# A change to a kernel

A Trainium2 kernel in raw Bass. Each change is traced through the code before it is run; then its result is given, and at the end why.

## The inputs

From the reference program:

~~~python
kernel_name = 'mk_xattn_ffn_d2_seqx_r8_ec6e37'
~~~

The reference program's inputs, by name, type and shape:

~~~text
x: float32 [4, 512, 128]
ctx_1024: float32 [4, 154, 128]
mask_BxS2_if0: int32 [4, 154]
L0_xattn_Wk: float32 [128, 128]
L0_xattn_bk: float32 [128]
L0_xattn_Wv: float32 [128, 128]
L0_xattn_bv: float32 [128]
L0_xattn_Wq: float32 [128, 128]
L0_xattn_bq: float32 [128]
L0_xattn_Woff: float32 [80, 128]
L0_xattn_boff: float32 [80]
L0_xattn_Wo: float32 [128, 128]
L0_xattn_bo: float32 [128]
L0_ffn_gate_w: float32 [32, 128]
L0_ffn_w1: float32 [32, 128, 96]
L0_ffn_w3: float32 [32, 128, 96]
L0_ffn_w2: float32 [32, 96, 128]
L0_ffn_e_bias: float32 [32]
L1_xattn_Wq: float32 [16, 128, 8]
L1_xattn_bq: float32 [16, 8]
L1_xattn_Wk: float32 [16, 128, 8]
L1_xattn_bk: float32 [16, 8]
L1_xattn_Wv: float32 [16, 128, 8]
L1_xattn_bv: float32 [16, 8]
L1_xattn_gamma: float32 [128]
L1_xattn_beta: float32 [128]
L1_ffn_gate_W: float32 [8, 128]
L1_ffn_W_gate: float32 [8, 512, 128]
L1_ffn_W_up: float32 [8, 512, 128]
L1_ffn_W_down: float32 [8, 128, 512]
~~~

## The kernel

This version passes the check below. Parts that the changes do not touch are left out, as marked.

~~~python
import math
from collections import namedtuple
from contextlib import ExitStack
import concourse.bass as bass
from concourse import mybir
F32 = mybir.dt.float32
F32R = mybir.dt.float32r
BF16 = mybir.dt.bfloat16
I32 = mybir.dt.int32
U32 = mybir.dt.uint32
ALU = mybir.AluOpType
ACT = mybir.ActivationFunctionType
AX_X = mybir.AxisListType.X
P = 128
B, S, D = 4, 512, 128
M = 154
H, HD = 16, 8
NK = 5
QT = S // P
GH = 4
NG = H // GH
HK = H * NK
CW = 162
E0, I0, K0 = 32, 96, 4
E1, F1D = 8, 512
C1 = E1 * F1D // P
SINK = 20
EPS = 1e-5
EXP_FLOOR = -87.33654
NT = B * QT
TOKENS = B * S
STEPS = NG * NK
ALL_STEPS = B * STEPS
PREP_SLOTS = 17
OH_LEAD = 2
SCATTER_FIRST = 24
POST_SLOTS = {9: [9], 10: [10], 11: [11], 12: [13], 13: [14], 14: [15], 15: [16], 16: [17], 17: [19], 18: [20], 19: [21, 22],
              20: [23], 21: [24], 22: [25], 23: [26], 24: [27]}
POST_LAST = max(POST_SLOTS)
HIGH_FIRST, HIGH_PIECES, LOW_PIECES = 44, 8, 4
SLOTS_OH = 4
PT_BANK = (7, 1)
PREP_USES = ("xnT", "qT", "qhg", "off", "tab1", "tab0", "dxT")
POST_USES = ("ctxT", "y", "xnT", "lg", "rank")
T0 = K0 * TOKENS // P + E0
REGION = TOKENS + P
XS_ROWS = E0 * REGION + T0 * P
PAIRS = T0 // 2
XPAIRS, YPAIRS = 6, 3
KV_EVERY, KV_FIRST = 3, 1
KV_BANKS = (7, 5)
KV_KINDS = ("keys", "keys", "values", "tail_values")
XB0, YB0 = 12, 6
SHIFTED = (0, 1, 7, 13, 19)
SCALED = [it for it in range(1, SINK - 1) if it + 1 not in SHIFTED]
K1 = 2
CHUNKS = F1D // P
TILES = K1 * TOKENS // P + E1 - 1
PAD_ROW = K1 * TOKENS
GATHERED = [16 * K0 * B] * QT + [0] * 2
SCATTERED = [16 * K0 * NT // 2] * 2 + [0]
XBUFS, YBUFS = 6, 3
PERIOD = 3 * NG
FRONT_FIRST, BACK_LAST = -11, 25
MAX_FIRST = -4
GATHER_FIRST, ADD_FIRST = -26, -16
Q_SLOTS = {-7: 0, -5: 1, -4: 2, -2: 3}
MAX_UNITS = []
# ... lines 69 to 74 left out
MAX_BANKS = (2, 6)
N_MAX = len(MAX_UNITS)
def slots_of(r_of_batch):
    return [(b, r_of_batch - PERIOD * b) for b in range(B)]
SIDE = {}
# ... lines 80 to 82 left out
        if _q in (3, 6, 9, 12):
            SIDE["ott", _b, _q // 3 - 1] = len(SIDE)
    for _b in range(B):
        _q = _r - PERIOD * _b
        if _q == -8:
            SIDE["xn2T", _b, 0] = len(SIDE)
        if _q in Q_SLOTS:
            SIDE["q", _b, Q_SLOTS[_q]] = len(SIDE)
        if _q == 23:
            SIDE["xn3T", _b, 0] = len(SIDE)
        if _q == 25:
            SIDE["cost", _b, 0] = len(SIDE)
N_CONSTS, N_LATE = 16, 19
INDEX_STEP = 17
GAP_EXPERTS = 0
Norm = namedtuple("Norm", "st mv var log rstd")
_OUTS = [((B, S, D), "float32")]
class Steps:
    def __init__(self, eng, sem):
        self.eng, self.sem, self.n = eng, sem, 0
    def tick(self, ins):
        self.n += 1
        return ins.then_inc(self.sem, 1)
    def settle(self):
        if self.n:
            self.eng.wait_ge(self.sem, self.n)
    def link(self, ins):
        self.tick(ins)
        self.settle()
def seq_kernel(nc, a, out):
    ctx = ExitStack()
    with ctx:
        def sb(name, shape, dt=F32, where=ctx):
            return where.enter_context(nc.sbuf_tensor(name, shape, dt))
        def sem(name):
            return ctx.enter_context(nc.semaphore(name))
        PS = ctx.enter_context(nc.psum_tensor("PS", [P, 8, 512], F32))
        index = nc.dram_tensor("index", [2, HK, S], BF16).ap()
        xs = nc.dram_tensor("xs", [XS_ROWS, D], F32).ap()
        ys = nc.dram_tensor("ys", [T0 * P, D], F32).ap()
        xrows = nc.dram_tensor("xrows", [TOKENS, D], F32).ap()
        zrows = nc.dram_tensor("zrows", [PAD_ROW + TILES * P, D], F32).ap()
# ... lines 125 to 156 left out
        onesb = sb("onesb", [P, P], BF16)
        ebase = sb("ebase", [P, E0])
        cx = sb("cx", [D, B, CW])
        XR = sb("XR", [P, NT, D])
        CST = sb("CST", [P, NT, E1])
# ... lines 162 to 170 left out
        def norm(n):
            return Norm(sb("st" + n, [P, QT, 6]), sb("mv" + n, [P, QT, 2]), sb("var" + n, [P, QT]), sb("log" + n, [P, QT]),
                        sb("rstd" + n, [P, QT]))
        NA, NB, NC = norm("a"), norm("b"), norm("c")
# ... lines 175 to 245 left out
        tbelow = psb("tbelow", [P, 2, E0, E0], BF16)
# ... lines 247 to 254 left out
        asb = lambda name, shape, dt=F32: sb(name, shape, dt, a_ctx)
# ... lines 256 to 258 left out
        qhi = asb("qhi", [P, 2, S], F32R)
        qtmp = asb("qtmp", [P, 2, S])
        Ex2 = asb("Ex2", [P, S])
        ots = asb("ots", [P, S])
        nmx = asb("nmx", [P, QT, GH])
        nmh = asb("nmh", [P, QT, GH], F32R)
        rden = asb("rden", [P, QT, GH])
        att = asb("att", [P, 2, QT, D])
        xn2 = asb("xn2", [P, QT, D])
        pnT = asb("pnT", [D, S])
        xn3T = asb("xn3T", [D, S])
        xn3 = xn1
        a_ctx.close()
        top_ctx.close()
        f_ctx = ExitStack()
        fsb = lambda name, shape, dt=F32: sb(name, shape, dt, f_ctx)
        with ExitStack() as raw_ctx:
            wg1r = sb("wg1r", [D, E1 * F1D], F32, raw_ctx)
            wu1r = sb("wu1r", [D, E1 * F1D], F32, raw_ctx)
        wg1l = fsb("wg1l", [D, E1 * F1D], F32R)
        wu1l = fsb("wu1l", [D, E1 * F1D], F32R)
        wd1 = fsb("wd1", [P, E1 * F1D])
        wg1h = fsb("wg1h", [D, E1 * F1D], F32R)
        wu1h = fsb("wu1h", [D, E1 * F1D], F32R)
        sR = fsb("sR", [P, NT, E1])
        sE = fsb("sE", [P, NT, E1])
        sG = fsb("sG", [P, NT, E1])
        sQ = fsb("sQ", [P, NT, E1])
        sT = fsb("sT", [P, NT, E1])
        srow = fsb("srow", [P, 4, NT])
        scol = fsb("scol", [P, 6, E1])
        smx = fsb("smx", [E1, 1])
        onesm = fsb("onesm", [P, P])
        keepm = fsb("keepm", [P, NT, E1])
        wdesc = fsb("wdesc", [P, E1])
        rbest = fsb("rbest", [P, 2, NT])
        pick = fsb("pick", [P, K1, NT, E1])
# ... lines 296 to 341 left out
        INV_SQRT = 1.0 / math.sqrt(HD)
        def prep_use(b, use):
            return len(PREP_USES) * b + PREP_USES.index(use)
        def post_use(b, use):
            return len(POST_USES) * b + POST_USES.index(use)
        def piece(n, pieces):
            width = E0 * 2 * I0 // pieces
            return slice(n * width, (n + 1) * width)
        def steps():
            for g in range(ALL_STEPS + STEPS + POST_LAST + 1 - STEPS):
                yield g
        def parts(g):
            b, n = divmod(g, STEPS)
            preps = [(b + 1, n)] if b + 1 < B and n < PREP_SLOTS else []
            posts = [(b - d, part) for d in (2, 1) if 0 <= b - d < B for part in POST_SLOTS.get(n + STEPS * (d - 1), ())]
            return preps, posts
        @block.sync
        def _(sp):
# ... lines 360 to 379 left out
            def store_index(b):
                sp.wait_ge(s["index_ready"], b + 1)
                sp.dma_start(index[b % 2], ibf[:]).then_inc(s["index_out"], 16)
            def spread(g):
                b, n = divmod(g, STEPS)
                if n == 0:
                    sp.wait_ge(s["index_out"], 16 * (b + 1))
                if g >= SLOTS_OH:
                    sp.wait_ge(s["g_ps"], g - SLOTS_OH + 1)
                rows = index[b % 2, GH * n:GH * n + GH]
                landed = s["oh_in%d" % (g % SLOTS_OH)]
                sp.dma_start(oh[:, g % SLOTS_OH, 0:GH, :], rows.unsqueeze(0).to_broadcast([P, GH, S])).then_inc(landed, 16)
                sp.dma_start(oh[:, g % SLOTS_OH, GH, :], rows.unsqueeze(0).to_broadcast([P // GH, GH, S])).then_inc(landed, 16)
# ... lines 393 to 398 left out
            def load_tile(i):
                if i % 4 == 0:
                    _, rows4[:] = nc.values_load_multi_w_load_instructions(tabi[0:1, 0, i:i + 4], [mybir.EngineType.SP], min_val=0, max_val=XS_ROWS - P)
                sp.dma_start(x0[:, i % XB0, :], xs[bass.ds(rows4[i % 4], P)]).then_inc(s["tile_in%d" % (i % XB0 // 2)], 16)
# ... lines 403 to 410 left out
            rows4 = []
            for i in range(XB0):
                load_tile(i)
            for m in range(XPAIRS, PAIRS):
                sp.wait_ge(s["x0_ps"], m - XPAIRS + 1)
                for i in (2 * m, 2 * m + 1):
                    load_tile(i)
            def store_rows(b):
                sp.wait_ge(s["xn3_ready"], b + 1)
                if b:
                    sp.wait_ge(s["xrows_out"], 16 * b)
                sp.dma_start(xrows[b * S:(b + 1) * S].rearrange("(t p) d -> p t d", p=P), xn3[:, b % 2]).then_inc(s["xrows_out"], 16)
            for b in range(B - 1):
                store_rows(b)
            sp.wait_ge(s["ot_ps"], B * NG)
            sp.wait_ge(s["ot_ev"], B * NG)
            for e in range(E1):
                cols = slice(e * F1D, (e + 1) * F1D)
                if e == 1:
                    store_rows(B - 1)
                sp.dma_start(wg1r[:, cols], a["wg1"][:, cols]).then_inc(s["expert_in"], 16)
                sp.dma_start(wu1r[:, cols], a["wu1"][:, cols]).then_inc(s["expert_in"], 16)
                sp.dma_start(wd1[:, cols], a["wd1"][:, cols]).then_inc(s["expert_in"], 16)
            for j in range(YBUFS):
                sp.wait_ge(s["scattered%d" % j], SCATTERED[j] + 16 * len(range(j, TILES, YBUFS)))
            results = zrows[0:PAD_ROW].rearrange("(k c p) d -> p k c d", k=K1, p=P)
            for b in range(B):
                for k in range(K1):
                    sp.dma_start(zb[:, b, k], results[:, k, b * QT:(b + 1) * QT]).then_inc(s["z_in%d" % b], 16)
            for b in range(B):
                sp.wait_ge(s["x_sum"], b + 1)
                sp.dma_start(out[b:b + 1].rearrange("a (t p) d -> p (a t) d", p=P), XR[:, b * QT:(b + 1) * QT])\
                  .then_inc(s["out_in"], 16)
            sp.wait_ge(s["out_in"], 16 * B)
        @block.gpsimd
        def _(pool):
# ... lines 447 to 452 left out
            def prep(b, n):
# ... lines 454 to 459 left out
                if n == 3:
                    if b == 0:
                        pool.wait_ge(s["late_in"], 16 * N_LATE)
                        pool.tensor_copy(irowb[:], irow[:]).then_inc(s["consts_made"], 1)
                        pool.tensor_copy(upperb[:], upper[:]).then_inc(s["consts_made"], 1)
                        pool.memset(onesb[:], 1.0).then_inc(s["consts_made"], 1)
                    pool.wait_ge(s["xn0_ready"], b + 1)
                    rows = XR[:, b * QT:(b + 1) * QT]
                    pool.tensor_tensor(rows, rows, bo[:].unsqueeze(1).to_broadcast([P, QT, D]), ALU.add).then_inc(s["bias_added"], 1)
                for i, (at, ch) in enumerate(((11, 1), (13, 0))):
                    if n == at:
                        tt = T1[:, b % 2]
                        pool.wait_ge(s["tab_f"], 4 * b + 2 * i + 2)
                        c.link(pool.tensor_copy(tt[:, 0, ch], tabf[:]))
                        pool.tensor_tensor(tabr[:], tabf[:], tt[:, 0, ch], ALU.subtract).then_inc(s["tab_split"], 1)
                        pool.wait_ge(s["tab_split"], 2 * b + i + 1)
                        c.link(pool.tensor_copy(tt[:, 1, ch], tabr[:]))
                        pool.tensor_tensor(tt[:, 2, ch], tabr[:], tt[:, 1, ch], ALU.subtract).then_inc(s["tab_ready"], 1)
                        pool.wait_ge(s["tab_ready"], 2 * b + i + 1)
            def weigh_values(q):
                pool.wait_ge(s["coef_ready"], q + 1)
                pool.wait_ge(s["vv_used"], NK * (q + 1))
                w = coef[:, q % 2].rearrange("p q k s -> p q (k s)").unsqueeze(2).to_broadcast([P, QT * GH, HD, NK * 2])
                v = vv[:, q % 3].rearrange("p q c k s -> p q c (k s)")
                pool.tensor_tensor(v, v, w, ALU.mult).then_inc(s["vw_ready"], 1)
            def scatter_rows(b, t):
                pool.wait_ge(s["rows_made"], b + 1)
                for k in range(K0):
                    pool.indirect_dma_start(xs[:], bass.IndirectOffsetOnAxis(ap=row0[:, QT * b + t, k:k + 1], axis=0),
                                            xn1[:, b % 2, t, :], None).then_inc(s["scattered%d" % (b % 2)], 16)
# ... lines 490 to 508 left out
            for j in range(YB0 // 2):
                pool.wait_ge(s["tile_out%d" % j], 16 * (PAIRS // YPAIRS))
            def gather_results(b, n):
                if b:
                    pool.wait_ge(s["x2_ready"], b)
                t = n // 2
                for k in range(n % 2 * 2, n % 2 * 2 + 2):
                    pool.indirect_dma_start(yb[:, b % 2, t, k, :], None, ys[:],
                                            bass.IndirectOffsetOnAxis(ap=yrow0[:, QT * b + t, k:k + 1], axis=0))\
                        .then_inc(s["gathered%d" % t], 16)
            def add_results(b, n):
                y = yb[:, b % 2]
                if n < 2:
                    half = slice(2 * n, 2 * n + 2)
                    for t in (2 * n, 2 * n + 1):
                        pool.wait_ge(s["gathered%d" % t], 16 * K0 * (b + 1))
                    w = w0all[:, b * QT + 2 * n:b * QT + 2 * n + 2].unsqueeze(3).to_broadcast([P, 2, K0, D])
                    c.link(pool.tensor_tensor(y[:, half], y[:, half], w, ALU.mult))
                    c.link(pool.tensor_tensor(y[:, half, 0:2], y[:, half, 0:2], y[:, half, 2:4], ALU.add))
                else:
                    c.link(pool.tensor_tensor(y[:, :, 0], y[:, :, 0], y[:, :, 1], ALU.add))
                    rows = XR[:, b * QT:(b + 1) * QT]
                    pool.tensor_tensor(rows, rows, y[:, :, 0], ALU.add).then_inc(s["x2_ready"], 1)
            def add_beta(b):
                rows = XR[:, b * QT:(b + 1) * QT]
                pool.wait_ge(s["xn2_ready"], b + 1)
                pool.tensor_tensor(rows, rows, beta[:].unsqueeze(1).to_broadcast([P, QT, D]), ALU.add).then_inc(s["beta_added"], 1)
            def add_attention(b):
                rows = XR[:, b * QT:(b + 1) * QT]
                pool.wait_ge(s["att_normed"], b + 1)
                pool.tensor_tensor(att[:, b % 2], att[:, b % 2], gamma[:].unsqueeze(1).to_broadcast([P, QT, D]), ALU.mult)\
                    .then_inc(s["att_scaled"], 1)
                pool.wait_ge(s["att_scaled"], b + 1)
                pool.wait_ge(s["beta_added"], b + 1)
                pool.tensor_tensor(rows, rows, att[:, b % 2], ALU.add).then_inc(s["x3_ready"], 1)
            for n in range(2 * QT):
                gather_results(0, n)
            for r in range(PERIOD + GATHER_FIRST, PERIOD * (B - 1) + BACK_LAST + 1):
                for b in range(B):
                    q = r - PERIOD * b
                    if q == -6:
                        add_beta(b)
                    if b and 0 <= q - GATHER_FIRST < 2 * QT:
                        gather_results(b, q - GATHER_FIRST)
                    if b and 0 <= q - ADD_FIRST < 3:
                        add_results(b, q - ADD_FIRST)
                    if q == 17:
                        add_attention(b)
            for e in range(E1):
                cols = slice(e * F1D, (e + 1) * F1D)
                pool.wait_ge(s["expert_in"], 48 * E1)
                for n, (high, low, raw) in enumerate(((wg1h, wg1l, wg1r), (wu1h, wu1l, wu1r))):
                    pool.tensor_copy(high[:, cols], raw[:, cols]).then_inc(s["experts1_split"], 1)
                    pool.wait_ge(s["experts1_split"], 4 * e + 2 * n + 1)
                    pool.tensor_tensor(low[:, cols], raw[:, cols], high[:, cols].bitcast(F32), ALU.subtract)\
                        .then_inc(s["experts1_split"], 1)
            def gather(i):
                if i >= XBUFS:
                    pool.wait_ge(s["xg_ps"], i - XBUFS + 1)
                pool.indirect_dma_start(xg[:, i % XBUFS, :], None, xrows[:],
                                        bass.IndirectOffsetOnAxis(ap=tok[:, i:i + 1], axis=0)).then_inc(s["gathered%d" % (i % XBUFS)], 16)
            def scatter(i):
                pool.wait_ge(s["yo_ready"], i + 1)
                pool.indirect_dma_start(zrows[:], bass.IndirectOffsetOnAxis(ap=dst[:, i:i + 1], axis=0),
                                        yo[:, i % YBUFS, :], None).then_inc(s["scattered%d" % (i % YBUFS)], 16)
            pool.wait_ge(s["tile_table_made"], 1)
            for i in range(XBUFS):
                gather(i)
# ... lines 577 to 582 left out
        def _(act):
            logs = Steps(act, s["act_step"])
            def deviation(nrm, x, n):
                act.wait_ge(s["var" + x], n)
                logs.link(act.activation(nrm.log[:], nrm.var[:], ACT.Ln))
                act.activation(nrm.rstd[:], nrm.log[:], ACT.Exp, scale=-0.5).then_inc(s["rs" + x], 1)
            def prep(b, n):
                if n == 1:
                    deviation(NA, "0", b + 1)
                if n == 2:
                    act.wait_ge(s["prep_ps"], prep_use(b, "xnT") + 1)
                    act.wait_ge(s["tab_ready"], 2 * b)
                    act.copy(xnT[:], PS[:, 4, :]).then_inc(s["prep_read"], 1)
                if n == 4:
                    act.wait_ge(s["prep_ps"], prep_use(b, "qT") + 1)
                    act.activation(qT[:], PS[:, 4, :], ACT.Identity, bias=bcol[:, 0:1]).then_inc(s["prep_read"], 1)
# ... lines 599 to 614 left out
            def tail_one_hot(g):
                slot = g % SLOTS_OH
                tail = oh[:, slot, GH, :]
                act.wait_ge(s["oh_in%d" % slot], 32 * (g // SLOTS_OH + 1))
                logs.link(act.activation(tail, tail, ACT.Abs, bias=pcol[:, 1:2], scale=-1.0))
                act.activation(tail, tail, ACT.Relu, bias=pcol[:, 6:7], scale=-1.0).then_inc(s["oh_tail"], 1)
# ... lines 621 to 626 left out
            for g in steps():
# ... lines 628 to 651 left out
                if g >= HIGH_FIRST and (g - HIGH_FIRST) % 3 == 0 and (g - HIGH_FIRST) // 3 < HIGH_PIECES:
                    cols = piece((g - HIGH_FIRST) // 3, HIGH_PIECES)
                    act.wait_ge(s["experts0_in"], 32)
                    act.copy(w0h[:, cols], w0r[:, cols]).then_inc(s["experts0_high"], 1)
            act.wait_ge(s["filled"], 1)
            for e in range(1, E0, 2):
# ... lines 658 to 660 left out
            def high_pair(m):
                act.wait_ge(s["x0_ps"], m + 1)
                if m >= 2:
                    act.wait_ge(s["gu_ps"], m - 1)
                act.copy(x0h[:, m % 2, :], PS[:, 0, 0:2 * P]).then_inc(s["x0h_ready"], 1)
            def keys_values(b, n):
                kind = KV_KINDS[n]
                bank = PS[:, KV_BANKS[n % 2 if b else 0], :]
                if kind == "keys":
                    act.wait_ge(s["k_ps"], 2 * b + n + 1)
                    if b:
                        act.wait_ge(s["kbd_ready"], 2 * b - 1 + n)
                    for i in range(2):
                        src, bias = bank[:, i * 256:i * 256 + M], bqk1[:, 1, 2 * n + i:2 * n + i + 1]
                        act.activation(ktmps[n][:, i, :], src, ACT.Identity, bias=bias)
                        last = act.activation(khis[n][:, i, :].bitcast(F32R), src, ACT.Identity, bias=bias)
                    last.then_inc(s["k_ev"], 1)
                if kind == "values":
                    act.wait_ge(s["v_ps"], 2 * b + 1)
                    act.copy(V1[:, b], bank).then_inc(s["v_ev"], 1)
                if kind == "tail_values":
                    act.wait_ge(s["v_ps"], 2 * b + 2)
                    act.wait_ge(s["zeros_made"], 4)
                    for j in range(GH):
                        w = slice(32 * j, 32 * j + 32)
                        last = act.copy(V2d[w, b, :, w], bank[w].rearrange("p (g j c) -> p g j c", g=NG, j=GH)[:, :, j, :])
                    last.then_inc(s["v_ev"], 1)
            high_pair(0)
            for m in range(PAIRS + 3):
# ... lines 690 to 697 left out
                if 1 <= m <= PAIRS:
                    u = m - 1
                    act.wait_ge(s["hT0_ps"], u + 1)
                    if u >= 2:
                        act.wait_ge(s["y0_ps"], u - 1)
                    act.copy(hT0[:, u % 2, :], PS[0:I0, 3 + u % 2, 0:2 * P]).then_inc(s["hT0_ready"], 1)
                if m >= 3:
# ... lines 705 to 714 left out
            def query(b, g):
                u = NG * b + g
                act.wait_ge(s["side_ps"], SIDE["q", b, g] + 1)
                if u >= 2:
                    act.wait_ge(s["qf_ready"], u - 1)
                act.activation(qtmp[:, u % 2, :], PS[:, 4, :], ACT.Identity, bias=bqk1[:, 0, g:g + 1])
                act.activation(qhi[:, u % 2, :], PS[:, 4, :], ACT.Identity, bias=bqk1[:, 0, g:g + 1]).then_inc(s["side_read"], 1)
            def exponentials(b, g, part):
                u = NG * b + g
                if part == 0:
                    if u >= 1:
                        act.wait_ge(s["ot_ps"], u)
                    act.wait_ge(s["s_b"], u + 1)
                    act.activation(Ex[:, 2:4, :], PS[:, 0:2, :], ACT.Exp, scale=INV_SQRT).then_inc(s["e_b"], 1)
# ... lines 729 to 733 left out
                if part == 2:
                    act.wait_ge(s["ot_ps"], u + 1)
                    if u >= 1:
                        act.wait_ge(s["side_ps"], SIDE["ott", (u - 1) // NG, (u - 1) % NG] + 1)
# ... lines 738 to 760 left out
            for it in range(SINK):
                if it in SHIFTED:
                    act.wait_ge(s["sk_row_in"], SHIFTED.index(it) + 1)
                    act.activation(sE[:], sR[:], ACT.Exp).then_inc(s["sk_row_exp"], 1)
                if it == 0:
# ... lines 766 to 773 left out
                else:
                    act.wait_ge(s["sk_col_inv"], SCALED.index(it) + 1)
                    act.activation(scol[:, 1, :], scol[:, 4, :], ACT.Ln).then_inc(s["sk_col_ln"], 1)
            act.wait_ge(s["sk_row_in"], len(SHIFTED) + 1)
            act.activation(sE[:], sR[:], ACT.Exp).then_inc(s["sk_row_exp"], 1)
            act.preload_act_table_set("silu_and_others")
            def high_rows(i):
                act.wait_ge(s["xg_ps"], i + 1)
                if i >= 2:
                    act.wait_ge(s["upp_ps"], i - 1)
                act.copy(xgh[:, i % 2, :], PS[:, 0, 0:P]).then_inc(s["xgh_ready"], 1)
# ... lines 785 to 799 left out
        def _(dve):
            dve.wait_ge(s["consts_in"], 16 * N_CONSTS)
            dve.wait_ge(s["consts_made"], 4)
            def norm_stats(c, nrm, src, var):
                for t in range(QT):
                    last = dve.bn_stats(nrm.st[:, t, :], src[:, t, :])
                c.link(last)
                for t in range(QT):
                    last = dve.bn_aggr(nrm.mv[:, t, :], nrm.st[:, t, :])
                c.link(last)
                dve.tensor_scalar(nrm.var[:], nrm.mv[:, :, 1], EPS, None, ALU.add).then_inc(s[var], 1)
            def norm_apply(nrm, src, to, x, n):
                dve.wait_ge(s["rs" + x], n)
                for t in range(QT):
                    last = dve.tensor_scalar(to[:, t, :], src[:, t, :], nrm.mv[:, t, 0:1], nrm.rstd[:, t:t + 1], ALU.subtract, ALU.mult)
                return last
            c = Steps(dve, s["dve_step"])
            length, minus_length, rlength = len3[:, 1:2], len3[:, 2:3], len3[:, 3:4]
            def prep(b, n):
# ... lines 819 to 850 left out
                if n == 13:
# ... lines 852 to 856 left out
                    c.settle()
                    dve.tensor_tensor(dxf[:], v0[:], v1[:], ALU.subtract).then_inc(s["index_ready"], 1)
                for i, (at, use) in enumerate(((11, "tab1"), (13, "tab0"))):
                    if n == at:
# ... lines 861 to 866 left out
                        dve.wait_ge(s["tab_f"], 4 * b + 2 * i + 1)
                        dve.tensor_tensor(t4[:, :, :, 1, :], ps[:, 1], t4[:, :, :, 0, :], ALU.subtract).then_inc(s["tab_f"], 1)
                        dve.wait_ge(s["tab_f"], 4 * b + 2 * i + 2)
                        dve.sem_inc(s["prep_read"], 1)
# ... lines 871 to 884 left out
            def post(b, n):
# ... lines 886 to 892 left out
                if b == B - 1 and n in (10, 15):
                    dve.wait_ge(s["experts0_high"], HIGH_PIECES)
                    for i in range(2):
                        cols = piece((n == 15) * 2 + i, LOW_PIECES)
                        dve.tensor_tensor(w0l[:, cols], w0r[:, cols], w0h[:, cols].bitcast(F32), ALU.subtract).then_inc(s["experts0_low"], 1)
                if n == 14:
                    if b >= 2:
# ... lines 900 to 939 left out
            def products(points):
                return dve.reduce_sum(pkr[:, points].rearrange("p k s q -> p (k s q)"),
                                      pk[:, points].rearrange("p k s q c -> p (k s q) c"), AX_X)
            def weigh(q):
                d = dxg[:, (q // NG) % 2, q % NG]
                c.link(dve.tensor_tensor(sc[:], pkr[:, :, 1, :], d, ALU.mult))
                c.link(dve.tensor_tensor(sc[:], sc[:], pkr[:, :, 0, :], ALU.add))
                c.link(dve.reduce_max(sm[:, 0, :], sc[:].rearrange("p k q -> p q k"), AX_X))
                dve.tensor_tensor(sc[:], sc[:], sm[:, 0, :].unsqueeze(1).to_broadcast([P, NK, QT * GH]), ALU.subtract)\
                   .then_inc(s["sc_in"], 1)
            def weights(q):
                d = dxg[:, (q // NG) % 2, q % NG]
                dve.wait_ge(s["sc_exp"], q + 1)
                w = coef[:, q % 2].rearrange("p q k s -> p k s q")
                c.link(dve.reduce_sum(sm[:, 1, :], ee[:].rearrange("p k q -> p q k"), AX_X))
                c.link(dve.reciprocal(sm[:, 2, :], sm[:, 1, :]))
                if q >= 2:
                    dve.wait_ge(s["vw_ready"], q - 1)
                c.link(dve.tensor_tensor(w[:, :, 0, :], ee[:], sm[:, 2, :].unsqueeze(1).to_broadcast([P, NK, QT * GH]), ALU.mult))
                dve.tensor_tensor(w[:, :, 1, :], w[:, :, 0, :], d, ALU.mult).then_inc(s["coef_ready"], 1)
            def combine(q):
                b, g = divmod(q, NG)
                dve.wait_ge(s["vw_ready"], q + 1)
                if g == 0 and b:
                    dve.wait_ge(s["post_ps"], post_use(b - 1, "ctxT") + 1)
                dve.reduce_sum(ctok[:, :, g * GH * HD:(g + 1) * GH * HD],
                               vv[:, q % 3].rearrange("p (t j) c k s -> p t (j c) (k s)", t=QT), AX_X).then_inc(s["comb_done"], 1)
            for n in range(PREP_SLOTS):
                prep(0, n)
            def one_hot(g):
                slot = g % SLOTS_OH
                dve.wait_ge(s["oh_in%d" % slot], 32 * (g // SLOTS_OH + 1))
                main = oh[:, slot, 0:GH, :]
                dve.tensor_scalar(main, main, pcol[:, 0:1], None, ALU.is_equal).then_inc(s["oh_main"], 1)
# ... lines 974 to 1026 left out
            def result_rows(n):
                part = slice(n % 2 * (NT * K0 // 2), (n % 2 + 1) * (NT * K0 // 2))
                shape = [P, NT * K0 // 2, E0]
                if n // 2 == 0:
                    c.link(dve.tensor_tensor(tsel[:, part], ids[:, part].unsqueeze(2).to_broadcast(shape),
                                             irow[:, 0:E0].unsqueeze(1).to_broadcast(shape), ALU.is_equal))
                if n // 2 == 1:
                    c.link(dve.tensor_tensor(tsel[:, part], tsel[:, part], skip.unsqueeze(1).to_broadcast(shape), ALU.mult))
                if n // 2 == 2:
                    c.link(dve.reduce_sum(ids[:, part], tsel[:, part], AX_X))
                if n == 5:
                    dve.tensor_tensor(yrow0[:].rearrange("p t k -> p (t k)"), back, ids, ALU.subtract).then_inc(s["yrows_made"], 1)
            def low_pair(m):
                dve.wait_ge(s["x0h_ready"], m + 1)
                if m >= 2:
                    dve.wait_ge(s["gu_ps"], m - 1)
                dve.tensor_tensor(x0l[:, m % 2, :], PS[:, 0, 0:2 * P], x0h[:, m % 2, :].bitcast(F32), ALU.subtract).then_inc(s["x0l_ready"], 1)
            def split_keys(b, n):
                dve.wait_ge(s["k_ev"], 2 * b + n + 1)
                if b == 0 and n == 0:
                    dve.wait_ge(s["zeros_made"], 4)
                gs_ = slice(2 * n, 2 * n + 2)
                for j in range(GH):
                    w = slice(32 * j, 32 * j + 32)
                    dve.scalar_tensor_tensor(out=Kbd[w, b, gs_, j, 0:M], in0=khis[n][w], scalar=pcol[w, 4:5],
                                             in1=ktmps[n][w], op0=ALU.mult, op1=ALU.add)
                    last = dve.scalar_tensor_tensor(out=Kb2[w, b, gs_, 32 * j:32 * j + M - P], in0=khis[n][w, :, P:M],
                                                    scalar=pcol[w, 4:5], in1=ktmps[n][w, :, P:M], op0=ALU.mult, op1=ALU.add)
                last.then_inc(s["kbd_ready"], 1)
# ... lines 1056 to 1076 left out
            for t in range(QT):
# ... lines 1078 to 1081 left out
                for k in range(K0):
                    last = dve.scalar_tensor_tensor(out=XR[:, t, :], in0=yb[:, 0, t, k, :], scalar=w0all[:, t, k:k + 1],
                                                    in1=XR[:, t, :], op0=ALU.mult, op1=ALU.add)
                    if t < QT - 1 or k < K0 - 1:
                        c.link(last)
            last.then_inc(s["x2_ready"], 1)
            def maxima(b, j):
                for n, (kind, g, t) in enumerate(MAX_UNITS):
# ... lines 1090 to 1100 left out
                    if t == QT - 1:
# ... lines 1102 to 1105 left out
                        dve.scalar_tensor_tensor(out=nm[:, :, :, 25], in0=nmx[:], scalar=-1.0, in1=nmh[:].bitcast(F32),
                                                 op0=ALU.mult, op1=ALU.subtract).then_inc(s["nm_ready"], 1)
                        dve.wait_ge(s["nm_ready"], NG * b + g + 1)
            def split_query(b, g):
                u = NG * b + g
                dve.wait_ge(s["side_read"], SIDE["q", b, g] + 1)
                if b >= 2:
                    dve.wait_ge(s["s_a"], NG * (b - 2) + g + 1)
                dve.scalar_tensor_tensor(out=qf[:, b % 2, g, :], in0=qhi[:, u % 2, :].bitcast(F32), scalar=pcol[:, 3:4],
                                         in1=qtmp[:, u % 2, :], op0=ALU.mult, op1=ALU.add).then_inc(s["qf_ready"], 1)
            def outputs(b, g):
                dve.wait_ge(s["side_ps"], SIDE["ott", b, g] + 1)
                if g == 0 and b >= 2:
                    dve.wait_ge(s["x3_ready"], b - 1)
                pt = PS[:, 4, :].rearrange("p (t j c) -> p t j c", t=QT, j=GH)
                c.link(dve.reciprocal(rden[:], pt[:, :, :, HD]))
                av = att[:, b % 2, :, g * GH * HD:(g + 1) * GH * HD].rearrange("p t (j c) -> p t j c", j=GH)
                for t in range(QT):
                    last = dve.tensor_tensor(av[:, t], pt[:, t, :, 0:HD], rden[:, t, :].unsqueeze(2).to_broadcast([P, GH, HD]), ALU.mult)
                last.then_inc(s["side_read"], 1)
            for r in range(FRONT_FIRST, PERIOD * (B - 1) + BACK_LAST + 1):
# ... lines 1127 to 1136 left out
                for b in range(B):
                    q = r - PERIOD * b
                    rows = XR[:, b * QT:(b + 1) * QT]
                    if q == -11:
                        dve.wait_ge(s["x2_ready"], b + 1)
                        norm_stats(c, NA, rows, "var2")
                    if q == -9:
# ... lines 1144 to 1154 left out
                    if q == 22:
                        if b >= 2:
                            dve.wait_ge(s["xrows_out"], 16 * (b - 1))
                        norm_apply(NC, rows, xn3[:, b % 2], "3", b + 1).then_inc(s["xn3_ready"], 1)
                    if q == 25:
                        dve.wait_ge(s["side_ps"], SIDE["cost", b, 0] + 1)
                        dve.tensor_scalar(CST[:, b * QT:(b + 1) * QT, :], PS[:, 4, 0:QT * E1].rearrange("p (t e) -> p t e", t=QT),
                                          -20.0, None, ALU.mult).then_inc(s["side_read"], 1)
            dve.wait_ge(s["side_read"], len(SIDE))
            dve.memset(onesm[:], 1.0).then_inc(s["sk_ones"], 1)
            c.tick(dve.memset(scol[:, 2:4, :], 0.0))
# ... lines 1166 to 1174 left out
            for it in range(SINK):
                if it in SHIFTED:
# ... lines 1177 to 1179 left out
                    c.link(dve.reduce_max(m, sR[:], AX_X))
                    dve.tensor_tensor(sR[:], sR[:], over_experts(m), ALU.subtract).then_inc(s["sk_row_in"], 1)
                    if it:
                        c.link(dve.tensor_tensor(v, v, logsum, ALU.add))
                    dve.wait_ge(s["sk_row_in"], SHIFTED.index(it) + 1)
                    if it == 0:
                        dve.reduce_max(scol[:, 0, :], sR[:].rearrange("p t e -> p e t"), AX_X).then_inc(s["sk_part_max"], 1)
                        dve.wait_ge(s["sk_turned"], 1)
                        dve.reduce_max(smx[:], PS[0:E1, 0, 0:P], AX_X).then_inc(s["sk_col_max"], 1)
                    dve.wait_ge(s["sk_row_exp"], SHIFTED.index(it) + 1)
                c.link(dve.reduce_sum(rowsum, sE[:], AX_X))
                if it == SINK - 1:
                    dve.sem_inc(s["sk_row_sum"], 1)
                c.link(dve.reciprocal(srow[:, 3, :], rowsum))
                if it == 0:
                    dve.wait_ge(s["sk_col_spread"], 1)
                    dve.tensor_tensor(sQ[:], sR[:], over_tokens(PS[:, 0, P:P + E1]), ALU.subtract).then_inc(s["sk_col_in"], 1)
                    c.link(dve.tensor_tensor(v, v, PS[:, 0, P:P + E1], ALU.add))
                    c.link(dve.tensor_tensor(sT[:], CST[:], over_tokens(v), ALU.subtract))
# ... lines 1199 to 1208 left out
                if it in SCALED:
                    dve.wait_ge(s["sk_col_sum"], it + 1)
                    dve.reciprocal(inverse, totals).then_inc(s["sk_col_inv"], 1)
                    dve.wait_ge(s["sk_col_inv"], SCALED.index(it) + 1)
                    c.link(dve.tensor_tensor(sE[:], sE[:], over_tokens(inverse), ALU.mult))
            dve.wait_ge(s["sk_row_ln"], 1)
# ... lines 1215 to 1218 left out
            c.link(dve.tensor_scalar(keepm[:], sR[:], EXP_FLOOR, None, ALU.is_ge))
            dve.wait_ge(s["sk_row_exp"], len(SHIFTED) + 1)
            c.link(dve.tensor_tensor(sE[:], sE[:], keepm[:], ALU.mult))
            left, desc = sE, wdesc[:].unsqueeze(1).to_broadcast([P, NT, E1])
# ... lines 1223 to 1279 left out
            def low_rows(i):
                dve.wait_ge(s["xgh_ready"], i + 1)
                if i >= 2:
                    dve.wait_ge(s["upp_ps"], i - 1)
                dve.tensor_tensor(xgl[:, i % 2, :], PS[:, 0, 0:P], xgh[:, i % 2, :].bitcast(F32), ALU.subtract).then_inc(s["xgl_ready"], 1)
            low_rows(0)
            for i in range(TILES + 2):
# ... lines 1287 to 1310 left out
        def _(pe):
            pe.wait_ge(s["consts_in"], 16 * N_CONSTS)
            def prep_free(b, use):
                u = prep_use(b, use)
                if u:
                    pe.wait_ge(s["prep_read"], u)
# ... lines 1317 to 1408 left out
            def turn_samples(m):
                pe.wait_ge(s["g_ev"], m + 1)
                if m >= 2:
                    pe.wait_ge(s["vv_used"], m - 1)
                for t in range(QT):
                    last = pe.transpose(PS[:, PT_BANK[m % 2], t * P:(t + 1) * P], gs[:, m % 2, t * P:(t + 1) * P], ident[:])
                last.then_inc(s["pt_ps"], 1)
# ... lines 1416 to 1434 left out
            def turn_pair(m):
                if m >= 1:
                    pe.wait_ge(s["x0l_ready"], m)
                pe.wait_ge(s["tile_in%d" % (m % XPAIRS)], 32 * (m // XPAIRS + 1))
                for i in (2 * m, 2 * m + 1):
                    last = pe.transpose(PS[:, 0, (i % 2) * P:(i % 2 + 1) * P], x0[:, i % XB0, :], ident[:])
                last.then_inc(s["x0_ps"], 1)
            def keys_values(b, n):
                kind = KV_KINDS[n]
                bank = PS[:, KV_BANKS[n % 2 if b else 0], :]
                if kind == "keys":
                    if b == 0 and n == 1:
                        pe.wait_ge(s["k_ev"], 1)
                    if b:
                        pe.wait_ge(s["v_ev"], 2 * b - 1 + n if b > 1 else 2)
                    for i in range(2):
                        g = 2 * n + i
                        last = pe.matmul(bank[:, i * 256:i * 256 + M], wk1[:, g * P:(g + 1) * P], cx[:, b, 1:1 + M], start=True, stop=True)
                    last.then_inc(s["k_ps"], 1)
                if kind == "values":
                    pe.wait_ge(s["k_ev"], 2 * b + (1 if b else 2))
                    pe.matmul(bank, cx[:, b, 1:1 + P], wv1[:], start=True, stop=False)
                    pe.matmul(bank, vrow[:, 1:1 + P], bv1[:], start=False, stop=True).then_inc(s["v_ps"], 1)
                if kind == "tail_values":
                    if b:
                        pe.wait_ge(s["k_ev"], 2 * b + 2)
                    else:
                        pe.wait_ge(s["v_ev"], 1)
                    pe.wait_ge(s["tailsp"], b + 1)
                    pe.matmul(bank, ctailp[:, b], wv1[:], start=True, stop=False)
                    pe.matmul(bank, vtailp[:], bv1[:], start=False, stop=True).then_inc(s["v_ps"], 1)
            pe.wait_ge(s["vv_used"], ALL_STEPS)
            def keep_busy(n):
                if KV_KINDS[n] == "keys":
                    pe.wait_ge(s["k_ev"], n + 1)
                else:
                    pe.wait_ge(s["v_ev"], n - 1)
                for _ in range(2):
                    pe.matmul(PS[:, 7, :], onesb[:], tbelow[:, 0].rearrange("p a b -> p (a b)")[:, 0:S], start=True, stop=True)
            def experts_of(m):
                _, e = nc.values_load_multi_w_load_instructions(tabi[0:1, 1, 2 * m:2 * m + 4], [mybir.EngineType.PE], min_val=0, max_val=E0 - 1)
                return list(e)
            turn_pair(0)
            expert = experts_of(0)
            for m in range(PAIRS + 2):
                if m + 1 < PAIRS:
                    turn_pair(m + 1)
                if m < PAIRS:
                    pe.wait_ge(s["x0h_ready"], m + 1)
                    pe.wait_ge(s["x0l_ready"], m + 1)
                    if m >= 2:
# ... lines 1486 to 1503 left out
                    last.then_inc(s["hT0_ps"], 1)
                if m >= 2:
                    u = m - 2
                    pe.wait_ge(s["hT0_ready"], u + 1)
                    if u >= 2:
                        pe.wait_ge(s["y0_ready"], u - 1)
                    for i in range(2):
                        last = pe.matmul(PS[:, 5 + u % 2, i * P:(i + 1) * P], hT0[:, u % 2, i * P:(i + 1) * P],
                                         wd0[:, bass.ds(expert[2 * u + i] * D, D)], start=True, stop=True)
                    last.then_inc(s["y0_ps"], 1)
                if m % KV_EVERY == KV_FIRST and m // KV_EVERY < len(KV_KINDS):
                    keys_values(0, m // KV_EVERY)
                elif KV_FIRST < m < PAIRS:
                    keep_busy(min((m - KV_FIRST) // KV_EVERY, len(KV_KINDS) - 1))
            pe.wait_ge(s["x0l_ready"], PAIRS)
            pe.wait_ge(s["h0_ready"], PAIRS)
            pe.wait_ge(s["hT0_ready"], PAIRS)
            pe.wait_ge(s["y0_ready"], PAIRS)
            for b in range(1, B):
                for n in range(len(KV_KINDS)):
                    keys_values(b, n)
            def side(*use):
                if SIDE[use]:
                    pe.wait_ge(s["side_read"], SIDE[use])
            def maxima(b, j):
                for n, (kind, g, t) in enumerate(MAX_UNITS):
# ... lines 1530 to 1537 left out
                    elif u == 0:
                        pe.wait_ge(s["v_ev"], 2 * B)
                    if kind == "turn":
                        pe.wait_ge(s["nm_ready"], NG * b + g + 1)
# ... lines 1542 to 1550 left out
            def turn_output(b, g):
                side("ott", b, g)
                pe.wait_ge(s["ot_ev"], NG * b + g + 1)
                for t in range(QT):
                    last = pe.transpose(PS[:, 4, t * P:(t + 1) * P], ots[:, t * P:(t + 1) * P], ident[:])
                last.then_inc(s["side_ps"], 1)
            def scores(b, g, part):
                u = NG * b + g
                q = qf[:, b % 2, g, :]
                if part == 0:
                    pe.wait_ge(s["mx_used"], N_MAX * b + MAX_UNITS.index(("turn", g, 0)) + 1)
                    if u == 0:
                        pe.wait_ge(s["k_ev"], 2 * B)
                    if u:
                        pe.wait_ge(s["ot_ev"], u)
# ... lines 1566 to 1574 left out
                if part == 2:
# ... lines 1576 to 1578 left out
                    for h in range(GH):
                        last = pe.matmul(PS[32 * h:32 * h + 32, 5, :], V1[:, b, g * P + 32 * h:g * P + 32 * h + 32],
                                         Ex[:, h, :], start=False, stop=True, skip_group_check=True)
                    last.then_inc(s["ot_ps"], 1)
            for r in range(FRONT_FIRST, PERIOD * (B - 1) + BACK_LAST + 1):
                for b in range(B):
# ... lines 1585 to 1640 left out
                    pe.wait_ge(s["lanes_made"], n // 8 + 1)
                last = pe.matmul(PS[:, 2, 0:3 * TILES], lane_of[:, n, :], tiles_of[:, n].rearrange("p v i -> p (v i)"),
                                 start=(n == 0), stop=(n == K1 * NT - 1))
            last.then_inc(s["tile_table_ps"], 1)
            def turn_rows(i):
                pe.wait_ge(s["gathered%d" % (i % XBUFS)], GATHERED[i % XBUFS] + 16 * (i // XBUFS + 1))
                if i >= 1:
                    pe.wait_ge(s["xgl_ready"], i)
                pe.transpose(PS[:, 0, 0:P], xg[:, i % XBUFS, :], ident[:]).then_inc(s["xg_ps"], 1)
            cols = []
            pe.wait_ge(s["owners_made"], 1)
            pe.wait_ge(s["experts1_split"], 4 * E1)
            pe.wait_ge(s["expert_in"], 48 * E1)
            turn_rows(0)
            for i in range(TILES + 2):
                if i < TILES:
                    col = pe.value_load(owneri[0:1, i:i + 1], min_val=0, max_val=(E1 - 1) * F1D)
                    cols.append(col)
                if i + 1 < TILES:
                    turn_rows(i + 1)
                if i < TILES:
                    pe.wait_ge(s["xgh_ready"], i + 1)
                    pe.wait_ge(s["xgl_ready"], i + 1)
                    xh, xl = xgh[:, i % 2, :], xgl[:, i % 2, :]
                    if i >= 2:
# ... lines 1666 to 1693 left out
def _layout(x, ctx_1024, mask_BxS2_if0, **w):
    import numpy as np
    f = np.float32
    def padded(m, slots, tail=()):
        fill = np.zeros(m.shape[:-1] + (32 - slots * HD,), f)
        fill[..., :len(tail)] = tail
        return np.concatenate([m] * slots + [fill], -1).reshape(m.shape[:-2] + (H * 32,))
# ... lines 1701 to 1714 left out
    a["locrow"] = np.tile(np.arange(S, dtype=f), (HK, 1))
    a["lower"] = np.tile(np.tril(np.ones((E1, E1), f), -1).reshape(1, -1), (P, 1))
    a["onerow"] = np.ones((1, P), f)
    a["irow"] = np.tile(np.arange(P, dtype=f), (P, 1))
# ... lines 1719 to 1723 left out
    a["vtailp"] = np.tile(v[:, P + 1:P + 33], (1, GH))
# ... lines 1725 to 1731 left out
    a["bo"] = np.tile(w["L0_xattn_bo"][None], (P, 1))
# ... lines 1733 to 1744 left out
    a["gamma"] = np.tile(w["L1_xattn_gamma"][None], (P, 1))
    a["beta"] = np.tile(w["L1_xattn_beta"][None], (P, 1))
    a["gw0"] = w["L0_ffn_gate_w"].T
    a["eb0"] = np.tile(w["L0_ffn_e_bias"][None], (P, 1))
# ... lines 1749 to 1752 left out
    a["ebase"] = np.tile(REGION * np.arange(E0, dtype=f), (P, 1))
# ... lines 1754 to 1759 left out
    a["mask"] = np.tile(mask_BxS2_if0[None], (HK, 1, 1))
    a["x"] = x
    return {k: np.ascontiguousarray(m) for k, m in a.items()}
def kernel(**inputs):
    import numpy as _np
    import concourse.bacc as _bacc
    from concourse.bass_utils import run_bass_kernel_spmd as _run
    nc = _bacc.Bacc("TRN2", target_bir_lowering=False, num_devices=1)
    arrays = _layout(**{k: _np.asarray(v) for k, v in inputs.items()})
    aps = {k: nc.dram_tensor("in_" + k, m.shape, mybir.dt.from_np(m.dtype), kind="ExternalInput").ap()
           for k, m in arrays.items()}
    out = nc.dram_tensor("out_0", _OUTS[0][0], F32, kind="ExternalOutput").ap()
    seq_kernel(nc, aps, out)
    r = _run(nc, [{"in_" + k: m for k, m in arrays.items()}], core_ids=[0])
    return r.results[0]["out_0"]
~~~

## The check

Each version is built for the chip and then run in the instruction-level simulator with its race detector on. The run must end, and the outputs must be finite and agree with the reference within bounds. A version can fail by a data race, a semaphore race, a deadlock, NaN or inf, wrong values, a read of memory that it has not written, or a refusal by the build. The simulator fills memory that was never written with NaN and refuses most reads of bytes that still belong to an earlier tile.

## Change 1, to the kernel above

~~~diff
--- before.py
+++ after.py
@@ -92,6 +92,7 @@
             SIDE["xn3T", _b, 0] = len(SIDE)
         if _q == 25:
             SIDE["cost", _b, 0] = len(SIDE)
+SPLIT_SLOTS = [25 + n for n in range(10)] + [38 + n for n in range(5)]
 N_CONSTS, N_LATE = 16, 19
 INDEX_STEP = 17
 GAP_EXPERTS = 0
@@ -268,18 +269,18 @@
         pnT = asb("pnT", [D, S])
         xn3T = asb("xn3T", [D, S])
         xn3 = xn1
+        with ExitStack() as raw_ctx:
+            wg1r = sb("wg1r", [D, E1 * F1D], F32, raw_ctx)
+            wu1r = sb("wu1r", [D, E1 * F1D], F32, raw_ctx)
+        wg1l = asb("wg1l", [D, E1 * F1D], F32R)
+        wu1l = asb("wu1l", [D, E1 * F1D], F32R)
         a_ctx.close()
         top_ctx.close()
         f_ctx = ExitStack()
         fsb = lambda name, shape, dt=F32: sb(name, shape, dt, f_ctx)
-        with ExitStack() as raw_ctx:
-            wg1r = sb("wg1r", [D, E1 * F1D], F32, raw_ctx)
-            wu1r = sb("wu1r", [D, E1 * F1D], F32, raw_ctx)
-        wg1l = fsb("wg1l", [D, E1 * F1D], F32R)
-        wu1l = fsb("wu1l", [D, E1 * F1D], F32R)
-        wd1 = fsb("wd1", [P, E1 * F1D])
         wg1h = fsb("wg1h", [D, E1 * F1D], F32R)
         wu1h = fsb("wu1h", [D, E1 * F1D], F32R)
+        wd1 = fsb("wd1", [P, E1 * F1D])
         sR = fsb("sR", [P, NT, E1])
         sE = fsb("sE", [P, NT, E1])
         sG = fsb("sG", [P, NT, E1])
@@ -420,17 +421,16 @@
                 if b:
                     sp.wait_ge(s["xrows_out"], 16 * b)
                 sp.dma_start(xrows[b * S:(b + 1) * S].rearrange("(t p) d -> p t d", p=P), xn3[:, b % 2]).then_inc(s["xrows_out"], 16)
+            sp.wait_ge(s["y0_ps"], PAIRS)
+            sp.wait_ge(s["x2_ready"], 1)
+            sp.dma_start(wg1r[:], a["wg1"]).then_inc(s["expert_in"], 16)
+            sp.dma_start(wu1r[:], a["wu1"]).then_inc(s["expert_in"], 16)
             for b in range(B - 1):
                 store_rows(b)
             sp.wait_ge(s["ot_ps"], B * NG)
             sp.wait_ge(s["ot_ev"], B * NG)
-            for e in range(E1):
-                cols = slice(e * F1D, (e + 1) * F1D)
-                if e == 1:
-                    store_rows(B - 1)
-                sp.dma_start(wg1r[:, cols], a["wg1"][:, cols]).then_inc(s["expert_in"], 16)
-                sp.dma_start(wu1r[:, cols], a["wu1"][:, cols]).then_inc(s["expert_in"], 16)
-                sp.dma_start(wd1[:, cols], a["wd1"][:, cols]).then_inc(s["expert_in"], 16)
+            sp.dma_start(wd1[:], a["wd1"]).then_inc(s["expert_in"], 16)
+            store_rows(B - 1)
             for j in range(YBUFS):
                 sp.wait_ge(s["scattered%d" % j], SCATTERED[j] + 16 * len(range(j, TILES, YBUFS)))
             results = zrows[0:PAD_ROW].rearrange("(k c p) d -> p k c d", k=K1, p=P)
@@ -541,6 +541,16 @@
                 pool.wait_ge(s["att_scaled"], b + 1)
                 pool.wait_ge(s["beta_added"], b + 1)
                 pool.tensor_tensor(rows, rows, att[:, b % 2], ALU.add).then_inc(s["x3_ready"], 1)
+            def split_expert(n):
+                high, low, raw = ((wg1h, wg1l, wg1r), (wu1h, wu1l, wu1r))[n // E1]
+                cols = slice(n % E1 * F1D, (n % E1 + 1) * F1D)
+                if n == 0:
+                    pool.wait_ge(s["expert_in"], 32)
+                if n % 5 == 0:
+                    pool.wait_ge(s["ot_ps"], NG * (n // 5 + 1))
+                pool.tensor_copy(high[:, cols], raw[:, cols]).then_inc(s["experts1_split"], 1)
+                pool.wait_ge(s["experts1_split"], 2 * n + 1)
+                pool.tensor_tensor(low[:, cols], raw[:, cols], high[:, cols].bitcast(F32), ALU.subtract).then_inc(s["experts1_split"], 1)
             for n in range(2 * QT):
                 gather_results(0, n)
             for r in range(PERIOD + GATHER_FIRST, PERIOD * (B - 1) + BACK_LAST + 1):
@@ -554,14 +564,9 @@
                         add_results(b, q - ADD_FIRST)
                     if q == 17:
                         add_attention(b)
-            for e in range(E1):
-                cols = slice(e * F1D, (e + 1) * F1D)
-                pool.wait_ge(s["expert_in"], 48 * E1)
-                for n, (high, low, raw) in enumerate(((wg1h, wg1l, wg1r), (wu1h, wu1l, wu1r))):
-                    pool.tensor_copy(high[:, cols], raw[:, cols]).then_inc(s["experts1_split"], 1)
-                    pool.wait_ge(s["experts1_split"], 4 * e + 2 * n + 1)
-                    pool.tensor_tensor(low[:, cols], raw[:, cols], high[:, cols].bitcast(F32), ALU.subtract)\
-                        .then_inc(s["experts1_split"], 1)
+                if r in SPLIT_SLOTS:
+                    split_expert(SPLIT_SLOTS.index(r))
+            split_expert(2 * E1 - 1)
             def gather(i):
                 if i >= XBUFS:
                     pool.wait_ge(s["xg_ps"], i - XBUFS + 1)
@@ -1464,13 +1469,6 @@
                     pe.matmul(bank, ctailp[:, b], wv1[:], start=True, stop=False)
                     pe.matmul(bank, vtailp[:], bv1[:], start=False, stop=True).then_inc(s["v_ps"], 1)
             pe.wait_ge(s["vv_used"], ALL_STEPS)
-            def keep_busy(n):
-                if KV_KINDS[n] == "keys":
-                    pe.wait_ge(s["k_ev"], n + 1)
-                else:
-                    pe.wait_ge(s["v_ev"], n - 1)
-                for _ in range(2):
-                    pe.matmul(PS[:, 7, :], onesb[:], tbelow[:, 0].rearrange("p a b -> p (a b)")[:, 0:S], start=True, stop=True)
             def experts_of(m):
                 _, e = nc.values_load_multi_w_load_instructions(tabi[0:1, 1, 2 * m:2 * m + 4], [mybir.EngineType.PE], min_val=0, max_val=E0 - 1)
                 return list(e)
@@ -1513,8 +1511,6 @@
                     last.then_inc(s["y0_ps"], 1)
                 if m % KV_EVERY == KV_FIRST and m // KV_EVERY < len(KV_KINDS):
                     keys_values(0, m // KV_EVERY)
-                elif KV_FIRST < m < PAIRS:
-                    keep_busy(min((m - KV_FIRST) // KV_EVERY, len(KV_KINDS) - 1))
             pe.wait_ge(s["x0l_ready"], PAIRS)
             pe.wait_ge(s["h0_ready"], PAIRS)
             pe.wait_ge(s["hT0_ready"], PAIRS)
@@ -1650,7 +1646,7 @@
             cols = []
             pe.wait_ge(s["owners_made"], 1)
             pe.wait_ge(s["experts1_split"], 4 * E1)
-            pe.wait_ge(s["expert_in"], 48 * E1)
+            pe.wait_ge(s["expert_in"], 48)
             turn_rows(0)
             for i in range(TILES + 2):
                 if i < TILES:
~~~

### Trace

1. The hunks, in order.
   - `SPLIT_SLOTS`: fifteen loop slots, 25..34 and 38..42.
   - Allocation: `wg1r`, `wu1r` and, over them, `wg1l`, `wu1l` move from the bottom of `f_ctx` to the end of `a_ctx`. `f_ctx` now begins `wg1h`, `wu1h`, `wd1`.
   - SP: two whole loads after `y0_ps >= PAIRS` and `x2_ready >= 1`. `wd1` is one load after attention, followed by `store_rows(B - 1)`.
   - Pool: `split_expert(n)`, sixteen pieces, fifteen inside the r loop and one after it. The old split loop is gone.
   - PE: `keep_busy` and its calls go (bank 7, `onesb`, `tbelow`). The `expert_in` wait becomes 48.

2. `expert_in`. SP increments it 16 + 16 for the raw weights and 16 for `wd1`, 48 in all. Pool waits 32 and PE waits 48. Question: can `wd1`'s partial increments help to meet Pool's 32? `wd1` is issued after `ot_ev >= 16`. The printed part 2 of `exponentials` for u = 15 waits `side_ps` for the ott use of (3,2). That turn waits `side_read >= SIDE["ott",3,2]`, so `outputs(3, 0)` has run. It waits `x3_ready >= 2`, which Pool gives in `add_attention(1)` at r = 12 + 17 = 29. Pool passed its wait for 32 at r = 25, so that wait can be met only by the two full loads. The Trainium skill's DMA page says that only the full count means landed data; 32 and 48 are both full counts. No ambiguity here.

3. Split counts. Piece n adds 1 for the copy and 1 for the subtract. The wait in between is `2 * n + 1`: 1 for n = 0, 15 for n = 7, 31 for n = 15. The total is 32 = `4 * E1`, as PE waits. Expert index and half: n = 7 gives gate columns 3584..4095, n = 8 gives `wu1` columns 0..511, and n = 15 gives `wu1` columns 3584..4095. All 16 slices are covered. The slots hold ten plus five, and n = 15 is called after the loop. The loop spans r = -14 to 61, so every slot occurs once.

4. Deadlock through SP's early waits. `y0_ps` reaches PAIRS in the PE loop at m = PAIRS + 1, with no use of expert-1 weights. The first `x2_ready` increment is DVE's last `scalar_tensor_tensor` over t and k, which needs batch 0's gathers. Those need the `tile_out` waits that Pool passes earlier, and SP has issued all its tile loads by then. `store_rows(0)` moves behind the two loads; it waits for `xn3_ready`, which cannot precede `x2_ready >= 1` anyway. No cycle among the printed lines.

5. Deadlock through Pool's `ot_ps` waits.
   - n = 0 at r = 25 needs 4. Batch 0's attention needs no later Pool step, since `outputs` waits for `x3_ready` only when b >= 2.
   - n = 5 at r = 30 needs 8. `x2_ready` for batch 3 came from `add_results` at r = 22. `add_beta(3)` is at r = 30 and stands before the split in that slot. Batch 1 attention ends near r = 24.
   - n = 10 at r = 38 needs 12. Batch 2 needs `x3_ready >= 1` (Pool r = 17). DVE's norm of batch 1 needs `x3_ready` 2 (Pool r = 29). The next Pool product is `add_attention(2)` at r = 41, whose result is used near q = 18 or later, r >= 42, after batch 2's scores.
   - n = 15 waits for 16 after r = 61, when `add_attention(3)` at r = 53 is already issued.
   Every wait is for work that comes before anything Pool still owes.

6. `wg1h` and `wu1h` now receive data while attention runs. Which bytes are under them? They are the first of `f_ctx`, so they start where `top_ctx` started. The declarations there are left out. Each piece is 512 * 4 = 2048 bytes and five pieces are 10240 bytes, guarded by one batch of `ot_ps`. The candidate is `Kbd[w, b, gs_, j, 0:M]`. With a row of 154 floats a batch would take 4 * 4 * 154 * 4 = 9856 bytes, and piece 4 (8192..10239) would touch batch 1 by 384 bytes under a wait for only batch 0. The slice `0:M`, however, shows a row possibly wider than M; 160 gives exactly 10240. The declaration is left out, so neither size can be asserted.

7. Granting that layout, the ordering holds. `ot_ps` is incremented by the last matmul of part 2, and the Trainium skill's TensorE page says that matmuls start and complete in program order. `ot_ps >= 4` therefore means that every earlier PE read of batch 0's keys is over. Pieces 0..4, 5..9, 10..14 and 15 fall in batches 0, 1, 2 and 3 and wait for 4, 8, 12 and 16. The DVE writes of the keys precede the PE reads through `kbd_ready`.

8. `wg1r` now lands above `xn3T`. New live attention buffers cannot lie there, since the stack allocator puts it after them. Older tenants of those bytes could be FFN-0 data. `y0_ps >= PAIRS` ends PE's reads of `wd0` and, by PE order, of the gate and up weights. `x2_ready >= 1` follows the gathers, which follow the completed `tile_out` stores, so the y evacuation is over too. The exact tenants are left out, but both waits cover the printed users.

9. `wg1l` over `wg1r`. `raw_ctx` closes before `wg1l` is allocated, so the same offsets result, with both pairs 16 KiB each. The subtract writes each element where its raw value was read, and `high` was taken before it and waited for. The next piece uses other columns. The operands are SBUF only, legal for GpSimd, with `bitcast(F32)` kept.

10. Does `f_ctx` run into `wg1l`? Its first three tensors take 48 KiB, and the sR family and `zb` (16 KiB if it is there) follow. Up to `wg1l` stand about 22 KiB of printed `a_ctx` tensors and others whose declarations are left out. Both ends are left out, so the totals cannot be formed. `wd1` keeps its old offset of 32 KiB and its load still waits for `ot_ps` and `ot_ev` at 16.

11. The sR family moves down from offset 80 KiB to 48 KiB. DVE first writes there after `side_read >= len(SIDE)`. That count includes the last cost use at q = 25, after all transposes, exponentials and `x3_ready` of batch 3. A late reader would be SP's `store_rows(B - 1)` from `xn3`, which is `xn1`. Its allocation is left out; it predates `a_ctx` and serves the FFN-0 scatter. This stays open on printed lines, with nothing showing an overlap.

12. `keep_busy` removal. It held extra `k_ev` and `v_ev` waits. `keys_values(0,1)` has its own `k_ev >= 1`, values has `k_ev >= 2`, and tail_values has `v_ev >= 1`. For b = 1, keys wait for `v_ev >= 2`, and `y0_ready` is waited for before bank 5 is reused. Bank 7 is never written before ACT's read is counted. No later wait depended on the dummy matmuls, which incremented nothing.

13. Weighing. The riskiest new access is Pool's write of `wg1h` pieces under live attention data, held by `pool.wait_ge(s["ot_ps"], NG * (n // 5 + 1))`. The step of five pieces matches a 160-float key row exactly. What stays possible is a data race from an unseen layout. The printed counts and orders close, so a pass is the forecast.

Verdict before the run: it passes the check (chance of passing: 72 in 100).

### Result

The version failed with a data race.

~~~text
RaceCondition: Single-core race (core 0)
READ(xrows) without proper synchronization with prior op WRITE(xrows) that updates xrows_out to 64, but this READ only waited on xrows_out >= 48. Both are SDMA packets (numbered per (queue, engine) ring, over the whole run, in the order their producers registered them): prior is packets on HWDGE queue of SP (qSPDynamicHW) engines 0,1,2,3,4,5,6,7,8,9,10,11,12,13,14,15 (#320 on engine 0); current is packet #136 on SWDGE queue 0 (qPoolDynamic) engine 12: different DMA queues, and nothing but a waited semaphore orders packets across queues. Remedy: wait the earlier DMA's semaphore before issuing t [cut]
Prior Instruction I-1995 :  SP DMACopy wait:S[xrows_out]>=48 out=[dt.float32@xrows_set+196608:[[128, 128], [16384, 4], [1, 128]]] in=[dt.float32@xn1_set+512:[[1024, 128], [128, 4], [1, 128]]] queue=qSPDynamicHW mode=Copy oob_is_err=True cce_op=AluOpType.bypass single_packet=False ant_dge_precooked=True  update:S[xrows_out]+=16
Current Instruction I-2761 :  PL DMACopy out=[dt.float32@xg_set+256:[[768, 128], [1, 128]]] in=[dt.float32@xrows_set:[[128, 2048], [1, 128]], dt.int32@tok_set+8:[[39, 128], [1, 1]], R[Pool_last_index_2759]] queue=qPoolDynamic mode=Copy oob_is_err=True cce_op=AluOpType.bypass single_packet=False ant_dge_precooked=False  update:S[gathered2]+=16
~~~

## Trying a fix

The prior write is `store_rows(3)`: offset 196608 = 3 * 512 * 128, its own wait 48, its completion 64. The read is `gather(8)`: `tok` offset 8, `xg` offset 256 for slot 2. The 48 credited to it likely comes from PE's `expert_in` wait, passed on through `xg_ps`. Before the change, Pool waited for `expert_in >= 48 * E1`; seven experts' loads followed the last store on SP's queue, and their completions covered it. The change leaves Pool a wait for 32 and issues even `wd1` before that store, so no weight load follows it. The message is cut in its remedy. A repair must make Pool wait for all four stores. Waiting before `gather(0)` covers every gather; reordering `wd1` would leave the first six gathers without any wait reaching it.

~~~diff
--- before.py
+++ after.py
@@ -578,4 +578,5 @@
                                         yo[:, i % YBUFS, :], None).then_inc(s["scattered%d" % (i % YBUFS)], 16)
             pool.wait_ge(s["tile_table_made"], 1)
+            pool.wait_ge(s["xrows_out"], 16 * B)
             for i in range(XBUFS):
                 gather(i)
~~~

Four stores add 16 each, so 64 means that every row of `xrows` has landed before `gather(0)`. SP issues the last store after `xn3_ready >= 4` and before its `scattered` waits, so it needs nothing from these gathers and no deadlock arises. No space is added. The remaining risk is a later overlap in the moved `f_ctx` tensors; the reported race comes after the Sinkhorn phase's accesses to them, which makes that less likely. Chance of passing: 88 in 100.

The patched version passed the check.

The run confirms that Pool's wait for 64 removes the reported race and that it neither deadlocks nor uncovers another fault in the simulator; the patched version was not run on a chip. It cures the fault. No part of the change is given up: only the gathers are held until the last store has landed. The same wait could stand anywhere between `split_expert(2 * E1 - 1)` and the first gather. The path of the 48 through PE remains likely, not shown.

## Why change 1 failed

Being issued later does not order a DMA on one queue after a DMA on another. As the Trainium skill's DMA page explains, the issuer must first have passed, itself or through other engines, a wait that proves the earlier data landed, normally on the earlier DMA's own semaphore. Before the change the cover was indirect: the same page says that a semaphore increment lands only after every earlier write from that SDMA engine, and store and loads, each over 128 partitions, used the same 16 engines. A chip could gather stale rows too, though the Sinkhorn phase in between likely hides it (not run).

The trace in hindsight. Step 2 counted `expert_in` only as proof that weights had landed: "32 and 48 are both full counts". It assumed that the old `48 * E1` guarded nothing else. Of that 384, 336 came from the 21 loads that the old SP loop issued after `store_rows(B - 1)`, and Pool awaited them all before `gather(0)`.

Step 4 followed only `store_rows(0)`, and step 11 took `store_rows(B - 1)` only as a reader of `xn3`. No step followed the written side: `xrows[b * S:(b + 1) * S]` against `gather`, whose source is `xrows[:]`. Inside the printed `gather` the one wait is for `xg_ps`, and only once i >= XBUFS. Before it stands `tile_table_made`, whose increment is left out; the message shows that no wait ahead of `gather(8)` covered the last store.

So step 13's "The printed counts and orders close" was false.

To carry over. When a change lowers a wait count or moves a DMA past others on its queue, list every earlier transfer whose landing the old count proved, and check that every access which relied on that landing is still ordered after it.
